# Transformer layer with latent attention, layer norms and ternary-weight feed-forward block

A Trainium2 kernel in raw Bass, and a series of changes to it. Each change is traced through the code, then its result is given.

The kernel runs a software pipeline over NB batches: step s normalises batch s + 2, builds queries and keys for s + 1, runs softmax and attention for s, projects the output of s - 1 and runs the feed-forward block of s - 2. Each engine except sync executes the same grid of eight slots by four segments, with the tasks of `TASKS_A` sharing the PSUM bank `GA` and those of `TASKS_F` sharing `GF`. A setup phase folds the projection weights, rounds `W1` and `W2` to ternary values and builds constants with gpsimd memsets counted by `cst`. All ordering between engines is by hand-written semaphore waits, whose thresholds inside the pipeline are computed from s and the place in the grid. The finished rows pass through the two halves of `ob`, which also serves as the hidden buffer `hf`, and are stored by the sync engine with one semaphore per half.

## The inputs

The reference program's inputs, by name, type and shape:

~~~text
L0_attn_h_t: float32 [16, 512, 256]
L0_attn_W_DQ: float32 [256, 32]
L0_attn_b_DQ: float32 [32]
L0_attn_W_UQ: float32 [32, 1024]
L0_attn_b_UQ: float32 [1024]
L0_attn_W_DKV: float32 [256, 32]
L0_attn_b_DKV: float32 [32]
L0_attn_W_UK: float32 [32, 1024]
L0_attn_b_UK: float32 [1024]
L0_attn_W_UV: float32 [32, 1024]
L0_attn_b_UV: float32 [1024]
L0_attn_W_QR: float32 [32, 256]
L0_attn_b_QR: float32 [256]
L0_attn_W_KR: float32 [256, 32]
L0_attn_b_KR: float32 [32]
L0_attn_W_O: float32 [1024, 256]
L0_attn_b_O: float32 [256]
L0_ffn_W1: float32 [1024, 256]
L0_ffn_b1: float32 [1024]
L0_ffn_W2: float32 [256, 1024]
L0_ffn_b2: float32 [256]
~~~

## The kernel

This version passes the check below.

~~~python
from contextlib import ExitStack
import concourse.bass as bass
from concourse import mybir
F32 = mybir.dt.float32
F32R = mybir.dt.float32r
ALU = mybir.AluOpType
ACT = mybir.ActivationFunctionType
AX = mybir.AxisListType
P = 128
SLOTS, SEGS = 8, 4
TASKS_A = {(0, 0): "X0", (0, 1): "X1", (0, 2): "K", (0, 3): "C", (1, 1): "Q0", (1, 3): "S", (2, 1): "Q1",
           (2, 3): "R1", (3, 1): "Q2", (4, 1): "Q3", (5, 1): "Q4", (5, 3): "V", (6, 1): "Q5", (6, 3): "R0",
           (7, 1): "Q6", (7, 3): "Q7"}
TASKS_F = {(0, 0): "H0", (0, 2): "H1", (1, 0): "H2", (1, 2): "H3", (2, 0): "H4", (2, 2): "H5", (3, 0): "H6",
           (3, 2): "H7", (4, 0): "O0", (4, 2): "Y0", (5, 0): "O1", (5, 2): "Y1", (6, 1): "T0", (6, 2): "Y2",
           (7, 1): "T1", (7, 2): "Y3"}
class Step:
    def __init__(self, s, nb, parity=None):
        self.s, self.full = s, parity is not None
        self.par = parity if self.full else s % 2
        live = lambda b: self.full or 0 <= b < nb
        self.ln, self.qk, self.sm, self.out, self.ffn = (live(s + d) for d in ((2, 1, 0, -1, -2)))
    def has_a(self, task):
        return self.sm if task == "R1" else self.qk
    def has_f(self, task):
        return self.ffn if task[0] in "HY" else self.out
def layer_kernel(nc, x, W_DQ, b_DQ, W_UQ, b_UQ, W_DKV, b_DKV, W_UK, b_UK, W_UV, b_UV, W_QR, b_QR, W_KR, b_KR,
                 W_O, b_O, W1, b1, W2, b2, out):
    NB, S, D = x.shape
    DC = W_DQ.shape[1]
    DR = W_KR.shape[1]
    H = W_QR.shape[1] // DR
    DK = W_UQ.shape[1] // H
    F = W1.shape[0]
    KD = D // P
    NF = F // P
    NT = S // P
    W = DC + DR
    G = 4
    NG = H // G
    KQ = 3 * DC + 2
    SCALE = float(DK + DR) ** -0.5
    MAGIC = 1.5 * 2.0 ** 23
    EPS = 1e-5
    assert (S, D, DC, DR, DK, H) == (512, 256, 32, 32, 128, SLOTS) and NT == SEGS and F == 1024 and NB % 2 == 0
    ctx = ExitStack()
    with ctx:
        def sb(name, shape, dt=F32):
            return ctx.enter_context(nc.sbuf_tensor(name, shape, dt))
        def sem(name):
            return ctx.enter_context(nc.semaphore(name))
        bank = [ctx.enter_context(nc.psum_tensor(n, [P, 512], F32))
                for n in ("bST0", "bST1", "bMX0", "bMX1", "bU", "bL", "bGA", "bGF")]
        ST, MX, U, L, GA, GF = bank[0:2], bank[2:4], bank[4], bank[5], bank[6], bank[7]
        ident = sb("ident", [P, P])
        identr = sb("identr", [P, P], F32R)
        ones32 = sb("ones32", [P, 32])
        neghalf = sb("neghalf", [P, NT])
        headmask = sb("headmask", [P, G])
        wk = sb("wk", [P, KD, P])
        wc = sb("wc", [P, KD, KQ])
        bk = sb("bk", [P, 1])
        bc = sb("bc", [P, 1])
        AQ = sb("AQ", [KQ, H, 2, W], F32R)
        AC = sb("AC", [KQ, H], F32R)
        M = sb("M", [P, NG, D])
        battn = sb("battn", [P, D])
        b2row = sb("b2row", [P, D])
        b1col = sb("b1col", [P, NF])
        w1T = sb("w1T", [P, KD, F], F32R)
        w2T = sb("w2T", [P, NF, D], F32R)
        xln = sb("xln", [P, NT, D])
        xT = sb("xT", [P, KD, S])
        yln = xT[:, :, :].rearrange("p k s -> p (k s)").rearrange("p (t d) -> p t d", t=NT)
        kf = sb("kf", [P, S])
        cq = sb("cq", [P, S], F32R)
        KA = [sb(f"KA{i}", [P, S], F32R) for i in range(2)]
        KB = [sb(f"KB{i}", [P, S], F32R) for i in range(2)]
        V = [sb(f"V{i}", [P, NT, DC]) for i in range(2)]
        QA = sb("QA", [P, H, S], F32R)
        QB = sb("QB", [W + G, H, S], F32R)
        rowmax = sb("rowmax", [P, H, NT])
        const = [sb(f"const{i}", [P, NT, H]) for i in range(2)]
        mfull = sb("mfull", [P, G, NT])
        shift = sb("shift", [P, NT, W + G], F32R)
        E = sb("E", [P, H, NT, S])
        esum = sb("esum", [P, G, S])
        un = sb("un", [P, NG, S])
        x2 = [sb(f"x2_{i}", [P, NT, D]) for i in range(2)]
        stats = sb("stats", [P, NT, 6])
        mv = sb("mv", [P, 2, NT, 2])
        carrier = sb("carrier", [1, 2])
        vareps = sb("vareps", [P, 2, NT])
        rstd = sb("rstd", [P, 2, NT])
        yh = sb("yh", [P, KD, S], F32R)
        yl = sb("yl", [P, KD, S], F32R)
        hh = sb("hh", [P, NF, S], F32R)
        hl = sb("hl", [P, NF, S], F32R)
        ob = sb("ob", [P, 2, D])
        hf = ob[:, :, :].rearrange("p a d -> p (a d)")
        cf = un[0:KQ, 1, :]
        Ef = E[:, :, :, :].rearrange("p h t s -> p (h t s)")
        w1n = Ef[:, 0:2048].rearrange("p (n d) -> p n d", n=NF)
        w2n = Ef[:, 2048:4096].rearrange("p (n f) -> p n f", n=KD)
        wo = Ef[:, 4096:6144].rearrange("p (h n) -> p h n", h=H)
        wuq = Ef[0:DC, 6144:7168]
        wuk = Ef[0:DC, 7168:8192]
        wuv = Ef[0:DC, 8192:9216]
        LQ = Ef[:, 9216:9216 + H * KQ].rearrange("p (h c) -> p h c", h=H)
        RK = Ef[:, 10240:10240 + H * (DC + 1)].rearrange("p (h c) -> p h c", h=H)
        uvT = Ef[:, 10624:10880].rearrange("p (h c) -> p h c", h=H)
        buvb = Ef[:, 11008:12032].rearrange("p (h c) -> p h c", h=H)
        AF = Ef[0:KQ, 12032:12032 + H * (W + 1)].rearrange("p (h c) -> p h c", h=H)
        alr = Ef[0:KQ, 12608:12608 + H * (W + 1)].rearrange("p (h c) -> p h c", h=H)
        colb = Ef[:, 13200:13200 + 3 * H].rearrange("p (k h) -> p k h", k=3)
        ones128 = Ef[:, 13312:13440]
        bot = Ef[:, 13440:13696]
        wabs = Ef[:, 13824:15872]
        gsum = Ef[:, 15900:15902]
        gcol = Ef[:, 15902:15904]
        grec = Ef[:, 15904:15906]
        w_at = sem("w_at")
        w_ff = sem("w_ff")
        memz = sem("memz")
        cst = sem("cst")
        su_pe = sem("su_pe")
        su_dve = sem("su_dve")
        su_act = sem("su_act")
        row_sent = sem("row_sent")
        x_in = sem("x_in")
        xln_done = sem("xln_done")
        ga_full = sem("ga_full")
        ga_free = sem("ga_free")
        gf_full = sem("gf_full")
        gf_free = sem("gf_free")
        k_done = sem("k_done")
        c_done = sem("c_done")
        qh_done = sem("qh_done")
        mx_full = sem("mx_full")
        mx_done = sem("mx_done")
        mf_done = sem("mf_done")
        sh_done = sem("sh_done")
        st_full = sem("st_full")
        e_done = sem("e_done")
        es_done = sem("es_done")
        pv_full = sem("pv_full")
        l_full = sem("l_full")
        rec_done = sem("rec_done")
        un_done = sem("un_done")
        xr_in = sem("xr_in")
        xb_done = sem("xb_done")
        st_done = sem("st_done")
        st2_done = sem("st2_done")
        mv_done = sem("mv_done")
        mv2_done = sem("mv2_done")
        ve_done = sem("ve_done")
        ve2_done = sem("ve2_done")
        rs_done = sem("rs_done")
        rs2_done = sem("rs2_done")
        yln_done = sem("yln_done")
        x2b_done = sem("x2b_done")
        yh_done = sem("yh_done")
        hh_done = sem("hh_done")
        hl_done = sem("hl_done")
        o_sent = [sem(f"o_sent{i}") for i in range(2)]
        def wait(eng, s, value):
            if isinstance(value, int) and value <= 0:
                return
            eng.wait_ge(s, value)
        N_AT = 31
        def a_index(st, task):
            mine = [t for t in TASKS_A.values() if st.has_a(t)].index(task)
            return mine if not st.full and st.s == -1 else st.s * len(TASKS_A) + (len(TASKS_A) - 1) + mine
        def f_index(st, task):
            mine = [t for t in TASKS_F.values() if st.has_f(t)].index(task)
            return mine if not st.full and st.s == 1 else (st.s - 2) * len(TASKS_F) + 4 + mine
        def before(st):
            return Step(st.s - 1, NB, 1 - st.par) if st.full else Step(st.s - 1, NB)
        def f_after_prev(st, task):
            if st.full:
                mine = list(TASKS_F.values()).index(task)
                return (st.s - 3) * len(TASKS_F) + 4 + mine + 1
            p = Step(st.s - 1, NB)
            return f_index(p, task) + 1 if p.has_f(task) else 0
        def steps(eng, body):
            for s in range(-2, 2):
                body(Step(s, NB))
            with eng.Fori(1, NB // 2 - 1) as pair:
                body(Step(pair * 2, NB, 0))
                body(Step(pair * 2 + 1, NB, 1))
            for s in range(NB - 2, NB + 2):
                body(Step(s, NB))
        block = ctx.enter_context(nc.Block())
        @block.sync
        def _(sp):
            def at(dst, src):
                with nc.allow_non_contiguous_dma(reason="short bias columns, once"):
                    sp.dma_start(dst, src).then_inc(w_at, 16)
            sp.wait_ge(memz, 2)
            sp.dma_start(xln[:, :, :], x[0].rearrange("(t p) d -> p t d", p=P)).then_inc(x_in, 16)
            at(wuq, W_UQ)
            at(wuk, W_UK)
            at(wuv, W_UV)
            for j in range(2):
                at(wk[:, :, j * W:j * W + DC], W_DKV.rearrange("(k p) c -> p k c", p=P))
                at(wk[:, :, j * W + DC:(j + 1) * W], W_KR.rearrange("(k p) c -> p k c", p=P))
                at(bk[j * W:j * W + DC, :], b_DKV.rearrange("(c a) -> c a", a=1))
                at(bk[j * W + DC:(j + 1) * W, :], b_KR.rearrange("(c a) -> c a", a=1))
            for j in range(3):
                at(wc[:, :, j * DC:(j + 1) * DC], W_DQ.rearrange("(k p) c -> p k c", p=P))
                at(bc[j * DC:(j + 1) * DC, :], b_DQ.rearrange("(c a) -> c a", a=1))
                at(AF[j * DC:(j + 1) * DC, :, DC:W], W_QR.rearrange("c (h r) -> c h r", h=H))
            for j in range(2):
                at(AF[3 * DC + j:3 * DC + j + 1, :, DC:W], b_QR.rearrange("(a h r) -> a h r", a=1, h=H))
            for j, b in enumerate((b_UQ, b_UK, b_UV)):
                at(colb[:, j, :], b.rearrange("(h p) -> p h", p=P))
            at(wo, W_O.rearrange("(h p) n -> p h n", p=P))
            at(bot, b_O.rearrange("(a n) -> a n", a=1).broadcast_to([P, D]))
            at(w1n, W1.rearrange("(n p) d -> p n d", p=P))
            at(w2n, W2.rearrange("(n p) f -> p n f", p=P))
            at(b1col[:, :], b1.rearrange("(n p) -> p n", p=P))
            at(b2row[:, :], b2.rearrange("(a n) -> a n", a=1).broadcast_to([P, D]))
            sp.wait_ge(su_dve, 9)
            sp.dma_start(AQ[KQ - 1:KQ, :, 0, :].bitcast(F32), alr[KQ - 1:KQ, :, 0:W]).then_inc(row_sent, 16)
            with nc.allow_non_contiguous_dma(reason="eight numbers"):
                sp.dma_start(AC[KQ - 1:KQ, :].bitcast(F32), alr[KQ - 1:KQ, :, W]).then_inc(row_sent, 16)
            def step(st):
                s = st.s
                if st.out:
                    wait(sp, gf_free, f_after_prev(st, "Y3"))
                    b = s - 1
                    sp.dma_start(x2[1 - st.par][:, :, :],
                                 x[bass.ds(b, 1)].rearrange("a (t p) d -> p (a t) d", p=P)).then_inc(xr_in, 16)
                if st.ln and not (not st.full and s == -2):
                    wait(sp, ga_full, a_index(st, "X1") + 1)
                    sp.dma_start(xln[:, :, :],
                                 x[bass.ds(s + 2, 1)].rearrange("a (t p) d -> p (a t) d", p=P)).then_inc(x_in, 16)
                if st.ffn:
                    for t in range(NT):
                        sp.wait_ge(gf_free, f_index(st, f"Y{t}") + 1)
                        sp.dma_start(out[bass.ds(s - 2, 1), t * P:(t + 1) * P, :].rearrange("a p d -> p (a d)"),
                                     ob[:, t % 2, :]).then_inc(o_sent[t % 2], 16)
            steps(sp, step)
            for i in range(2):
                sp.wait_ge(o_sent[i], 16 * NB * NT // 2)
        @block.gpsimd
        def _(pool):
            g = nc.gpsimd
            g.memset(wc[:, :, :], 0.0).then_inc(memz, 1)
            g.memset(bc[:, :], 0.0).then_inc(memz, 1)
            g.memset(ident[:, :], 0.0).then_inc(cst, 1)
            g.memset(headmask[:, :], 0.0).then_inc(cst, 1)
            pool.wait_ge(cst, 2)
            g.affine_select(out=ident[:, :], in_=ident[:, :], compare_op=ALU.not_equal, fill=1.0, base=0,
                            pattern=[[-1, P]], channel_multiplier=1).then_inc(cst, 1)
            g.affine_select(out=headmask[:, :], in_=headmask[:, :], compare_op=ALU.not_equal, fill=1.0, base=-W,
                            pattern=[[-1, G]], channel_multiplier=1).then_inc(cst, 1)
            g.memset(ones32[:, :], 1.0).then_inc(cst, 1)
            g.memset(neghalf[:, :], -0.5).then_inc(cst, 1)
            g.memset(ones128, 1.0).then_inc(cst, 1)
            g.memset(shift[:, :, :].bitcast(F32), 0.0).then_inc(cst, 1)
            def shift_group(b, par, gr, prev_full):
                pool.wait_ge(mx_done, b * H * NT + (gr + 1) * G * NT)
                c = const[par][:, :, gr * G:(gr + 1) * G].rearrange("p t h -> p h t")
                g.tensor_tensor(mfull[:, :, :], rowmax[:, gr * G:(gr + 1) * G, :], c, ALU.add).then_inc(mf_done, 1)
                pool.wait_ge(mf_done, b * NG + gr + 1)
                wait(pool, ga_full, prev_full)
                g.tensor_tensor(shift[:, :, W:W + G].rearrange("p t h -> p h t"), c, mfull[:, :, :],
                                ALU.subtract).then_inc(sh_done, 1)
            def step(st):
                s = st.s
                for h in range(SLOTS):
                    if st.out and h == 0:
                        pool.wait_ge(xr_in, s * 16)
                        g.tensor_tensor(x2[1 - st.par][:, :, :], x2[1 - st.par][:, :, :],
                                        battn[:, None, :].broadcast_to([P, NT, D]), ALU.add).then_inc(xb_done, 1)
                    for t in range(SEGS):
                        if st.sm and h == 2 and t == 2:
                            shift_group(s, st.par, 1, a_index(before(st), "R0") + 1)
                        if st.qk and h == 6 and t == 2:
                            wait(pool, ga_free, a_index(st, "S") + 1)
                            shift_group(s + 1, 1 - st.par, 0, a_index(st, "R1") + 1 if st.sm else 0)
                        if st.ln and h == 4 and t == 2:
                            pool.wait_ge(ve_done, s + 3)
                            g.tensor_tensor(rstd[:, 0, :], vareps[:, 0, :], neghalf[:, :], ALU.pow).then_inc(rs_done, 1)
                        if st.out and h == 5 and t == 2:
                            pool.wait_ge(ve2_done, s)
                            g.tensor_tensor(rstd[:, 1, :], vareps[:, 1, :], neghalf[:, :], ALU.pow).then_inc(rs2_done, 1)
                        if st.out and h == 6 and t == 3:
                            pool.wait_ge(yln_done, s)
                            g.tensor_tensor(x2[1 - st.par][:, :, :], x2[1 - st.par][:, :, :],
                                            b2row[:, None, :].broadcast_to([P, NT, D]), ALU.add).then_inc(x2b_done, 1)
                        if st.sm and t >= 1:
                            pool.wait_ge(e_done, s * H * NT + h * NT + t + 1)
                            if t == 1 and h % G == 0:
                                wait(pool, l_full, s * NG + h // G)
                            if t > 1:
                                pool.wait_ge(es_done, s * 3 * H + 3 * h + t - 1)
                            first = E[:, h, 0, :] if t == 1 else esum[:, h % G, :]
                            g.tensor_tensor(esum[:, h % G, :], first, E[:, h, t, :], ALU.add).then_inc(es_done, 1)
                        task = TASKS_F.get((h, t), "")
                        if st.ffn and task.startswith("H"):
                            f = int(task[1])
                            pool.wait_ge(hh_done, (s - 2) * NF + f + 1)
                            g.tensor_tensor(hl[:, f, :], hf, hh[:, f, :], ALU.subtract).then_inc(hl_done, 1)
            steps(pool, step)
        @block.scalar
        def _(act):
            a = nc.scalar
            act.wait_ge(w_at, 16 * N_AT)
            for j in range(2):
                if j:
                    act.wait_ge(su_act, 1)
                a.activation(wabs, Ef[:, 2048 * j:2048 * (j + 1)], ACT.Abs, accum_out=gsum[:, j:j + 1]).then_inc(su_act, 1)
            def step(st):
                s = st.s
                for h in range(SLOTS):
                    for t in range(SEGS):
                        if st.sm:
                            n = s * H * NT + h * NT + t
                            if t == 0:
                                wait(act, pv_full, (s - 1) * NG * NT + (h // G + 1) * NT)
                                wait(act, es_done, (s - 1) * 3 * H + 3 * h + 3)
                            act.wait_ge(st_full, n + 1)
                            a.activation(E[:, h, t, :], ST[t % 2][:, :], ACT.Exp, scale=SCALE).then_inc(e_done, 1)
                        task = TASKS_A.get((h, t), "")
                        if task and st.has_a(task):
                            n = a_index(st, task)
                            act_a_task(st, task, n)
                        task = TASKS_F.get((h, t), "")
                        if task and st.has_f(task):
                            act_f_task(st, task, f_index(st, task))
            def act_a_task(st, task, n):
                kind = task[0]
                b = st.s + 1
                if kind in "XKCVR":
                    act.wait_ge(ga_full, n + 1)
                if kind == "X":
                    a.activation(xT[:, int(task[1]), :], GA[:, :], ACT.Copy).then_inc(ga_free, 1)
                elif kind == "K":
                    wait(act, k_done, 2 * b)
                    a.activation(kf[:, :], GA[:, :], ACT.Identity, bias=bk[:, 0:1]).then_inc(ga_free, 1)
                elif kind == "C":
                    wait(act, c_done, 2 * b)
                    a.activation(cf, GA[0:KQ, :], ACT.Identity, bias=bc[0:KQ, 0:1]).then_inc(ga_free, 1)
                elif kind == "V":
                    wait(act, pv_full, (st.s) * NG * NT)
                    a.activation(V[1 - st.par][:, :, :].rearrange("p t c -> p (t c)"), GA[:, 0:NT * DC],
                                 ACT.Copy).then_inc(ga_free, 1)
                elif kind == "R":
                    gr = int(task[1])
                    if gr == 1:
                        wait(act, st_full, st.s * H * NT)
                    else:
                        wait(act, st_full, st.s * H * NT + G * NT if st.sm else 0)
                    for j in range(G):
                        last = a.activation(QB[W:W + G, gr * G + j, :], GA[W:W + G, :], ACT.Copy,
                                            scale=headmask[W:W + G, j:j + 1])
                    last.then_inc(ga_free, 1)
                elif kind == "Q":
                    h = int(task[1])
                    act.wait_ge(ga_full, n + 1)
                    if st.sm:
                        wait(act, st_full, st.s * H * NT + (h + 1) * NT)
                        wait(act, mx_full, st.s * H * NT + (h + 1) * NT)
                    a.activation(QA[:, h, :], GA[:, :], ACT.Copy).then_inc(qh_done, 1)
                    a.activation(QB[0:W, h, :], GA[0:W, :], ACT.Copy).then_inc(qh_done, 1)
            def act_f_task(st, task, n):
                kind = task[0]
                if kind == "T":
                    act.wait_ge(gf_full, n + 1)
                    a.activation(yh[:, int(task[1]), :], GF[:, :], ACT.Copy).then_inc(yh_done, 1)
                elif kind == "H":
                    f = int(task[1])
                    act.wait_ge(gf_full, n + 1)
                    wait(act, hl_done, (st.s - 2) * NF + f)
                    if f == 0:
                        for i in range(2):
                            wait(act, o_sent[i], 8 * NT * (st.s - 2))
                    a.activation(hf, GF[:, :], ACT.Relu, bias=b1col[:, f:f + 1]).then_inc(gf_free, 1)
            steps(act, step)
        @block.vector
        def _(dve):
            v = nc.vector
            done = [0]
            def su(ins):
                done[0] += 1
                ins.then_inc(su_dve, 1)
            dve.wait_ge(memz, 2)
            v.memset(bc[3 * DC:3 * DC + 2, :], 1.0)
            for i in range(2):
                v.memset(KB[i][W:W + G, :].bitcast(F32), 1.0)
            dve.wait_ge(cst, 8)
            su(v.tensor_copy(identr[:, :], ident[:, :]))
            dve.wait_ge(w_at, 16 * N_AT)
            dve.wait_ge(su_pe, 1)
            tq = bank[0][:, 0:H * DC].rearrange("p (h c) -> p h c", h=H)
            tk = bank[0][:, H * DC:2 * H * DC].rearrange("p (h c) -> p h c", h=H)
            for j in range(3):
                v.tensor_copy(LQ[:, :, j * DC:(j + 1) * DC], tq)
            for j in range(2):
                v.tensor_copy(LQ[:, :, 3 * DC + j], colb[:, 0, :])
            v.tensor_copy(RK[:, :, 0:DC], tk)
            v.tensor_copy(RK[:, :, DC], colb[:, 1, :])
            v.tensor_copy(uvT, bank[1][:, 0:H * DC].rearrange("p (h c) -> p h c", h=H))
            su(v.tensor_copy(buvb, colb[:, 2, :, None].broadcast_to([P, H, P])))
            dve.wait_ge(su_pe, 2)
            ap = bank[2][0:KQ, 0:H * (DC + 1)].rearrange("p (h c) -> p h c", h=H)
            su(v.tensor_copy(AF[:, :, 0:DC], ap[:, :, 0:DC]))
            su(v.tensor_copy(AF[:, :, W], ap[:, :, DC]))
            dve.wait_ge(su_dve, 4)
            su(v.tensor_copy(AQ[:, :, 0, :], AF[:, :, 0:W]))
            su(v.tensor_copy(AC[:, :], AF[:, :, W]))
            dve.wait_ge(su_dve, 6)
            v.tensor_tensor(alr[:, :, 0:W], AF[:, :, 0:W], AQ[:, :, 0, :], ALU.subtract)
            su(v.tensor_tensor(alr[:, :, W], AF[:, :, W], AC[:, :], ALU.subtract))
            dve.wait_ge(su_dve, 7)
            lo = slice(2 * DC, 3 * DC)
            su(v.tensor_copy(AQ[lo, :, 0, :], alr[lo, :, 0:W]))
            su(v.tensor_copy(AC[lo, :], alr[lo, :, W]))
            dve.wait_ge(su_pe, 3)
            v.tensor_copy(M[:, 0, :], bank[3][:, 0:D])
            v.tensor_copy(M[:, 1, :], bank[3][:, D:2 * D])
            su(v.tensor_tensor(battn[:, :], bank[4][:, 0:D], bot, ALU.add))
            dve.wait_ge(row_sent, 32)
            v.tensor_copy(AQ[:, :, 1, :], AQ[:, :, 0, :])
            dve.wait_ge(su_pe, 4)
            su(v.tensor_scalar(gcol, bank[5][:, 0:2], 1.0 / (F * D), EPS, ALU.mult, ALU.add))
            dve.wait_ge(su_dve, 11)
            su(v.reciprocal(grec, gcol))
            dve.wait_ge(su_dve, 12)
            for j in range(2):
                wj = Ef[:, 2048 * j:2048 * (j + 1)]
                su(v.tensor_scalar(wj, wj, grec[:, j:j + 1], MAGIC, ALU.mult, ALU.add))
                dve.wait_ge(su_dve, done[0])
                su(v.tensor_scalar(wj, wj, -MAGIC, 1.0, ALU.add, ALU.min))
            assert done[0] == 16
            for i in range(8):
                dve.wait_ge(su_pe, 5 + i)
                if i < 4:
                    dst = w1T[:, i // 2, (i % 2) * 512:(i % 2 + 1) * 512]
                else:
                    dst = w2T[:, 2 * (i - 4):2 * (i - 4) + 2, :].rearrange("p n d -> p (n d)")
                su(v.tensor_scalar(dst, bank[i][:, :], -1.0, None, ALU.max))
            def ln_stats(src, which, ready, made, mvd, ved, b):
                ready()
                for t in range(NT):
                    last = v.bn_stats(stats[:, t, :], src[:, t, :])
                last.then_inc(made, 1)
                dve.wait_ge(made, b + 1)
                v.memset(carrier[0:1, which:which + 1], 0.0)
                for t in range(NT):
                    last = v.bn_aggr(mv[:, which, t, :], stats[:, t, :])
                last.then_inc(mvd, 1)
                dve.wait_ge(mvd, b + 1)
                v.tensor_scalar(vareps[:, which, :], mv[:, which, :, 1], EPS, None, ALU.add).then_inc(ved, 1)
            def step(st):
                s = st.s
                for h in range(SLOTS):
                    for t in range(SEGS):
                        task = TASKS_A.get((h, t), "")
                        if task and st.has_a(task):
                            dve_a_task(st, task, a_index(st, task))
                        if (h >= 2 and st.qk) or (h < 2 and st.sm):
                            b, head = (s + 1, h - 2) if h >= 2 else (s, h + 6)
                            if t == 0:
                                wait(dve, mf_done, (b - 1) * NG + head // G + 1)
                            dve.wait_ge(mx_full, b * H * NT + head * NT + t + 1)
                            v.reduce_max(rowmax[:, head, t:t + 1], MX[t % 2][:, :], AX.X).then_inc(mx_done, 1)
                        task = TASKS_F.get((h, t), "")
                        if task and st.has_f(task):
                            dve_f_task(st, task, f_index(st, task))
                        if (h == 2 and st.out) or (h == 6 and st.sm):
                            b, gr = (s - 1, 1) if h == 2 else (s, 0)
                            dve.wait_ge(l_full, b * NG + gr + 1)
                            c = slice(t * P, (t + 1) * P)
                            if t == 0 and gr == 0:
                                wait(dve, gf_full, f_index(st, "O1") + 1 if st.out else 0)
                            if t == 0 and gr == 1 and st.qk:
                                dve.wait_ge(c_done, 2 * (s + 1) + 2)
                            v.reciprocal(un[:, gr, c], L[:, c]).then_inc(rec_done, 1)
                        if (h == 3 and t == 2 and st.out) or (h == 7 and t == 2 and st.sm):
                            b, gr = (s - 1, 1) if h == 3 else (s, 0)
                            dve.wait_ge(pv_full, (b * NG + gr + 1) * NT)
                            dve.wait_ge(rec_done, (b * NG + gr + 1) * 4)
                            v.tensor_tensor(un[:, gr, :], U[:, :], un[:, gr, :], ALU.mult).then_inc(un_done, 1)
                        if st.ln and (h, t) == (4, 1):
                            ln_stats(xln, 0, lambda: dve.wait_ge(x_in, (s + 3) * 16), st_done, mv_done, ve_done, s + 2)
                        if st.ln and (h, t) == (5, 3):
                            dve.wait_ge(rs_done, s + 3)
                            for i in range(NT):
                                last = v.tensor_scalar(xln[:, i, :], xln[:, i, :], mv[:, 0, i, 0:1],
                                                       rstd[:, 0, i:i + 1], ALU.subtract, ALU.mult)
                            last.then_inc(xln_done, 1)
                        if st.out and (h, t) == (5, 1):
                            ln_stats(x2[1 - st.par], 1, lambda: dve.wait_ge(gf_free, f_index(st, "O1") + 1),
                                     st2_done, mv2_done, ve2_done, s - 1)
                        if st.out and (h, t) == (6, 0):
                            dve.wait_ge(rs2_done, s)
                            if st.qk:
                                dve.wait_ge(ga_full, a_index(st, "C") + 1)
                            for i in range(NT):
                                last = v.tensor_scalar(yln[:, i, :], x2[1 - st.par][:, i, :], mv[:, 1, i, 0:1],
                                                       rstd[:, 1, i:i + 1], ALU.subtract, ALU.mult)
                            last.then_inc(yln_done, 1)
            def dve_a_task(st, task, n):
                kind = task[0]
                b, p = st.s + 1, 1 - st.par
                if kind == "K":
                    dve.wait_ge(ga_free, n + 1)
                    wait(dve, st_full, (b - 1) * H * NT)
                    v.tensor_copy(KA[p][:, :], kf[:, :]).then_inc(k_done, 1)
                    dve.wait_ge(k_done, 2 * b + 1)
                    v.tensor_tensor(KB[p][0:W, :], kf[0:W, :], KA[p][0:W, :], ALU.subtract).then_inc(k_done, 1)
                elif kind == "C":
                    dve.wait_ge(ga_free, n + 1)
                    v.tensor_copy(cq[0:KQ, :], cf).then_inc(c_done, 1)
                    dve.wait_ge(c_done, 2 * b + 1)
                    mid = slice(DC, 2 * DC)
                    v.tensor_tensor(cq[mid, :], cf[mid, :], cq[mid, :], ALU.subtract).then_inc(c_done, 1)
                elif kind == "S":
                    dve.wait_ge(ga_full, n + 1)
                    v.tensor_copy(const[p][:, :, :].rearrange("p t h -> p (t h)"), GA[:, 0:NT * H]).then_inc(ga_free, 1)
                elif kind == "Q":
                    h = int(task[1])
                    dve.wait_ge(qh_done, b * 2 * H + 2 * h + 2)
                    v.tensor_tensor(QA[W:2 * W, h, :], GA[W:2 * W, :], QA[W:2 * W, h, :],
                                    ALU.subtract).then_inc(ga_free, 1)
            def dve_f_task(st, task, n):
                kind = task[0]
                if kind == "O":
                    i = int(task[1])
                    dve.wait_ge(gf_full, n + 1)
                    dve.wait_ge(xb_done, st.s)
                    two = x2[1 - st.par][:, 2 * i:2 * i + 2, :].rearrange("p t d -> p (t d)")
                    v.tensor_tensor(two, GF[:, :], two, ALU.add).then_inc(gf_free, 1)
                elif kind == "T":
                    k = int(task[1])
                    dve.wait_ge(yh_done, (st.s - 1) * KD + k + 1)
                    v.tensor_tensor(yl[:, k, :], GF[:, :], yh[:, k, :], ALU.subtract).then_inc(gf_free, 1)
                elif kind == "H":
                    f = int(task[1])
                    dve.wait_ge(gf_free, n + 1)
                    v.tensor_copy(hh[:, f, :], hf).then_inc(hh_done, 1)
                elif kind == "Y":
                    i = int(task[1])
                    dve.wait_ge(gf_full, n + 1)
                    if i == 0:
                        dve.wait_ge(x2b_done, st.s - 1)
                    if i == 0:
                        dve.wait_ge(hl_done, (st.s - 1) * NF)
                    if i >= 2:
                        dve.wait_ge(o_sent[i % 2], 8 * NT * (st.s - 2) + 16)
                    v.tensor_tensor(ob[:, i % 2, :], GF[:, 0:D], x2[st.par][:, i, :], ALU.add).then_inc(gf_free, 1)
            steps(dve, step)
        @block.tensor
        def _(pe):
            mm = nc.tensor.matmul
            tr = nc.tensor.transpose
            pe.wait_ge(cst, 8)
            pe.wait_ge(w_at, 16 * N_AT)
            for j, (w, bk_) in enumerate(((wuq, bank[0]), (wuk, bank[0]), (wuv, bank[1]))):
                for h in range(H):
                    c = (j % 2) * H * DC + h * DC
                    last = tr(bk_[:, c:c + DC], w[:, h * DK:(h + 1) * DK], ident[0:DC, 0:DC])
            last.then_inc(su_pe, 1)
            pe.wait_ge(su_dve, 2)
            for h in range(H):
                last = mm(bank[2][0:KQ, h * (DC + 1):(h + 1) * (DC + 1)], LQ[:, h, :], RK[:, h, :], start=True, stop=True)
            last.then_inc(su_pe, 1)
            for h in range(H):
                r = (h % G) * DC
                mm(bank[3][r:r + DC, (h // G) * D:(h // G + 1) * D], uvT[:, h, :], wo[:, h, :], start=True, stop=True)
            for h in range(H):
                last = mm(bank[4][:, 0:D], buvb[:, h, :], wo[:, h, :], start=(h == 0), stop=(h == H - 1))
            last.then_inc(su_pe, 1)
            pe.wait_ge(su_act, 2)
            mm(bank[5][:, 0:2], ones128, gsum, start=True, stop=True).then_inc(su_pe, 1)
            pe.wait_ge(su_dve, 16)
            for i in range(8):
                for j in range(4):
                    if i < 4:
                        src = w1n[:, (i % 2) * 4 + j, (i // 2) * P:(i // 2 + 1) * P]
                    else:
                        n = 2 * (i - 4) + j // 2
                        src = w2n[:, j % 2, n * P:(n + 1) * P]
                    last = tr(bank[i][:, j * P:(j + 1) * P], src, ident[:, :])
                last.then_inc(su_pe, 1)
            pe.wait_ge(su_dve, 24)
            pe.wait_ge(row_sent, 32)
            def step(st):
                s = st.s
                for h in range(SLOTS):
                    for t in range(SEGS):
                        tok = slice(t * P, (t + 1) * P)
                        if st.sm:
                            n = s * H * NT + h * NT + t
                            if (h, t) == (0, 0):
                                pe.wait_ge(ga_free, a_index(before(st), "R0") + 1)
                            if (h, t) == (G, 0):
                                pe.wait_ge(ga_free, a_index(st, "R1") + 1)
                            wait(pe, e_done, n - 1)
                            mm(ST[t % 2][:, :], KA[st.par][:, tok], QA[:, h, :], start=True, stop=False)
                            mm(ST[t % 2][:, :], KB[st.par][0:W + G, tok], QB[:, h, :], start=False,
                               stop=True).then_inc(st_full, 1)
                        task = TASKS_A.get((h, t), "")
                        if task and st.has_a(task):
                            pe_a_task(st, task, a_index(st, task))
                        if (h >= 2 and st.qk) or (h < 2 and st.sm):
                            b, head, p = (s + 1, h - 2, 1 - st.par) if h >= 2 else (s, h + 6, st.par)
                            if t == 0:
                                src = st if h >= 2 else before(st)
                                pe.wait_ge(ga_free, a_index(src, f"Q{head}") + 1)
                            wait(pe, mx_done, b * H * NT + head * NT + t - 1)
                            mm(MX[t % 2][:, :], QA[:, head, tok], KA[p][:, :], start=True, stop=True).then_inc(mx_full, 1)
                        task = TASKS_F.get((h, t), "")
                        if task and st.has_f(task):
                            pe_f_task(st, task, f_index(st, task))
                        if t == 1 and ((h < G and st.out) or (h >= G and st.sm)):
                            b, gr, p = (s - 1, 1, 1 - st.par) if h < G else (s, 0, st.par)
                            i = h % G
                            if i == 0:
                                pe.wait_ge(e_done, (b * H + (gr + 1) * G) * NT)
                                wait(pe, un_done, b * NG + gr)
                            for j in range(G):
                                r = slice(j * DC, (j + 1) * DC)
                                last = mm(U[r, :], V[p][:, i, :], E[:, gr * G + j, i, :], start=(i == 0),
                                          stop=(i == NT - 1))
                            last.then_inc(pv_full, 1)
                        if t == 2 and ((h == 0 and st.out) or (h == G and st.sm)):
                            b, gr = (s - 1, 1) if h == 0 else (s, 0)
                            pe.wait_ge(es_done, (b * H + (gr + 1) * G) * 3)
                            wait(pe, rec_done, (b * NG + gr) * 4)
                            for j in range(G):
                                r = slice(j * DC, (j + 1) * DC)
                                last = mm(L[r, :], ones32[:, :], esum[:, j, :], start=True, stop=True)
                            last.then_inc(l_full, 1)
            def pe_a_task(st, task, n):
                kind = task[0]
                b, p = st.s + 1, 1 - st.par
                wait(pe, ga_free, n)
                if kind == "X":
                    if task == "X0":
                        pe.wait_ge(xln_done, b + 1)
                    for t in range(NT):
                        last = tr(GA[:, t * P:(t + 1) * P], xln[:, t, int(task[1]) * P:(int(task[1]) + 1) * P], ident[:, :])
                elif kind in "KC":
                    w = wk if kind == "K" else wc
                    for k in range(KD):
                        last = mm(GA[0:(P if kind == "K" else KQ), :], w[:, k, :], xT[:, k, :], start=(k == 0), stop=(k == KD - 1))
                elif kind == "Q":
                    if task == "Q0":
                        pe.wait_ge(c_done, 2 * b + 2)
                    last = mm(GA[:, :], AQ[:, int(task[1]), :, :].rearrange("k a c -> k (a c)"), cq[0:KQ, :], start=True, stop=True)
                elif kind == "S":
                    for t in range(NT):
                        last = mm(GA[:, t * H:(t + 1) * H], cq[0:KQ, t * P:(t + 1) * P], AC[:, :], start=True, stop=True)
                elif kind == "V":
                    for t in range(NT):
                        last = mm(GA[:, t * DC:(t + 1) * DC], kf[0:DC, t * P:(t + 1) * P], ident[0:DC, 0:DC],
                                  start=True, stop=True)
                elif kind == "R":
                    gr = int(task[1])
                    pe.wait_ge(sh_done, (st.s if gr else b) * NG + gr + 1)
                    for t in range(NT):
                        last = mm(GA[0:W + G, t * P:(t + 1) * P], shift[:, t, :], identr[:, :], start=True, stop=True)
                last.then_inc(ga_full, 1)
            def pe_f_task(st, task, n):
                kind = task[0]
                wait(pe, gf_free, n)
                i = int(task[1])
                if kind == "O":
                    if i == 0:
                        pe.wait_ge(un_done, st.s * NG)
                    for t in range(2):
                        q = slice((2 * i + t) * P, (2 * i + t + 1) * P)
                        for gr in range(NG):
                            last = mm(GF[:, t * D:(t + 1) * D], un[:, gr, q], M[:, gr, :], start=(gr == 0), stop=(gr == NG - 1))
                elif kind == "T":
                    if i == 0:
                        pe.wait_ge(yln_done, st.s)
                    for t in range(NT):
                        last = tr(GF[:, t * P:(t + 1) * P], yln[:, t, i * P:(i + 1) * P], ident[:, :])
                elif kind == "H":
                    f = slice(i * P, (i + 1) * P)
                    for k in range(KD):
                        mm(GF[:, :], w1T[:, k, f], yh[:, k, :], start=(k == 0), stop=False)
                        last = mm(GF[:, :], w1T[:, k, f], yl[:, k, :], start=False, stop=(k == KD - 1))
                elif kind == "Y":
                    q = slice(i * P, (i + 1) * P)
                    if i == 0:
                        pe.wait_ge(hl_done, (st.s - 1) * NF)
                    for f in range(NF):
                        mm(GF[:, 0:D], hh[:, f, q], w2T[:, f, :], start=(f == 0), stop=False)
                        last = mm(GF[:, 0:D], hl[:, f, q], w2T[:, f, :], start=False, stop=(f == NF - 1))
                last.then_inc(gf_full, 1)
            steps(pe, step)
_INS = ["L0_attn_h_t", "L0_attn_W_DQ", "L0_attn_b_DQ", "L0_attn_W_UQ", "L0_attn_b_UQ", "L0_attn_W_DKV",
        "L0_attn_b_DKV", "L0_attn_W_UK", "L0_attn_b_UK", "L0_attn_W_UV", "L0_attn_b_UV", "L0_attn_W_QR",
        "L0_attn_b_QR", "L0_attn_W_KR", "L0_attn_b_KR", "L0_attn_W_O", "L0_attn_b_O", "L0_ffn_W1", "L0_ffn_b1",
        "L0_ffn_W2", "L0_ffn_b2"]
def kernel(**inputs):
    import numpy as _np
    import concourse.bacc as _bacc
    from concourse import mybir as _mybir
    from concourse.bass_utils import run_bass_kernel_spmd as _run
    nc = _bacc.Bacc("TRN2", target_bir_lowering=False, num_devices=1)
    arrays, args = {}, []
    for name in _INS:
        a = _np.ascontiguousarray(inputs[name])
        arrays[f"in_{name}"] = a
        args.append(nc.dram_tensor(f"in_{name}", a.shape, _mybir.dt.from_np(a.dtype), kind="ExternalInput").ap())
    shape = inputs["L0_attn_h_t"].shape
    args.append(nc.dram_tensor("out_0", shape, F32, kind="ExternalOutput").ap())
    layer_kernel(nc, *args)
    r = _run(nc, [arrays], core_ids=[0])
    return r.results[0]["out_0"]
~~~

## The check

Each version is built for the chip and then run in the instruction-level simulator with its race detector on. The run must end, and the outputs must be finite and agree with the reference within bounds. A version can fail by a data race (a PSUM bank conflict among them), a semaphore race, a deadlock, NaN or inf, wrong values, a read of memory that it has not written, or a refusal by the build. The simulator fills memory that was never written with NaN and refuses most reads of bytes that still belong to an earlier tile.

## Change 1, to the kernel above

~~~diff
--- before.py
+++ after.py
@@ -162,7 +162,7 @@
         yh_done = sem("yh_done")
         hh_done = sem("hh_done")
         hl_done = sem("hl_done")
-        o_sent = [sem(f"o_sent{i}") for i in range(2)]
+        o_sent = sem("o_sent")
         def wait(eng, s, value):
             if isinstance(value, int) and value <= 0:
                 return
@@ -239,10 +239,9 @@
                     for t in range(NT):
                         sp.wait_ge(gf_free, f_index(st, f"Y{t}") + 1)
                         sp.dma_start(out[bass.ds(s - 2, 1), t * P:(t + 1) * P, :].rearrange("a p d -> p (a d)"),
-                                     ob[:, t % 2, :]).then_inc(o_sent[t % 2], 16)
+                                     ob[:, t % 2, :]).then_inc(o_sent, 16)
             steps(sp, step)
-            for i in range(2):
-                sp.wait_ge(o_sent[i], 16 * NB * NT // 2)
+            sp.wait_ge(o_sent, 16 * NB * NT)
         @block.gpsimd
         def _(pool):
             g = nc.gpsimd
@@ -375,8 +374,7 @@
                     act.wait_ge(gf_full, n + 1)
                     wait(act, hl_done, (st.s - 2) * NF + f)
                     if f == 0:
-                        for i in range(2):
-                            wait(act, o_sent[i], 8 * NT * (st.s - 2))
+                        wait(act, o_sent, 16 * (st.s - 2) * NT)
                     a.activation(hf, GF[:, :], ACT.Relu, bias=b1col[:, f:f + 1]).then_inc(gf_free, 1)
             steps(act, step)
         @block.vector
@@ -550,7 +548,7 @@
                     if i == 0:
                         dve.wait_ge(hl_done, (st.s - 1) * NF)
                     if i >= 2:
-                        dve.wait_ge(o_sent[i % 2], 8 * NT * (st.s - 2) + 16)
+                        dve.wait_ge(o_sent, 16 * ((st.s - 2) * NT + i - 1))
                     v.tensor_tensor(ob[:, i % 2, :], GF[:, 0:D], x2[st.par][:, i, :], ALU.add).then_inc(gf_free, 1)
             steps(dve, step)
         @block.tensor
~~~

The change replaces the two semaphores `o_sent[0]` and `o_sent[1]`, one per half of `ob`, with a single `o_sent` that every output store increments by 16, and rescales all the waits on it. Two things are to be checked: whether the `o_sent` threshold before `Y2` and `Y3` shows that the store from that half of `ob` has landed, and whether the `H0` wait covers every earlier store before `hf` is written.

Before `Y2` the vector engine runs `dve.wait_ge(o_sent, 16 * ((st.s - 2) * NT + i - 1))`. In the first feed-forward step, s = 2, this is 16 and stands for the store of `ob[:, 0, :]` at t = 0. The store at t = 1 adds 16 to the same semaphore, and the sync engine issues it once `gf_free` counts `Y1`, a task that precedes `Y2`. No line makes it wait for the first store.

Both stores can therefore be in flight at the wait. The Trainium skill, "DMA: Bandwidth & Descriptors", states that a transfer's 16 arrives as separate increments from its DMA engines, and that two transfers sharing a semaphore can fill each other's count. Eight engines done with both stores make 16 while the other eight still read `ob[:, 0, :]`, which `Y2` then overwrites. `Y3` at 32 meets the t = 2 store likewise, but later.

The `H0` wait, `16 * (st.s - 2) * NT`, equals all stores of the s - 2 earlier feed-forward steps, and no store of the current step can precede `H0`. It holds; the `Y2` wait is a semaphore race.

Verdict: it fails with a semaphore race.

Result: the version failed with a semaphore race.

~~~text
SemaphoreRace: DVE (I-3316) waits for semaphore $143 o_sent >= 16, which can be met by SP (I-139) (incremented it to 16) and also by SP (I-147) (incremented it to 32): on hardware the wait may pass after either.
~~~

## Change 2, to the kernel above

~~~diff
--- before.py
+++ after.py
@@ -242,7 +242,7 @@
                                      ob[:, t % 2, :]).then_inc(o_sent[t % 2], 16)
             steps(sp, step)
             for i in range(2):
-                sp.wait_ge(o_sent[i], 16 * NB * NT // 2)
+                sp.wait_ge(o_sent[i], 8 * NB * NT + 16)
         @block.gpsimd
         def _(pool):
             g = nc.gpsimd
~~~

The change sets the closing waits of the sync engine on `o_sent[0]` and `o_sent[1]` to `8 * NB * NT + 16`, where they were `16 * NB * NT // 2`. Two things are to be checked: whether the increments that reach each `o_sent[i]` over the whole run add up to the new threshold, and whether the closing waits cover the last store from each half of `ob`.

Only `.then_inc(o_sent[t % 2], 16)` on the output stores adds to these semaphores. A step with `st.ffn` issues four stores: t = 0 and 2 add to `o_sent[0]`, t = 1 and 3 to `o_sent[1]`, so each gains 32. `st.ffn` holds when s - 2 lies in 0 to NB - 1, which the loop and the last four steps give exactly NB times. Each semaphore ends at 32 * NB, which is `8 * NB * NT` with NT = 4. The new threshold is `8 * NB * NT + 16`, one store more than the program contains.

The closing waits stand after `steps(sp, step)`, so every store has been issued by then. With the last store of a half landed, its semaphore stands at 32 * NB, and that full sum is already what covers the store.

The sync engine meets `o_sent[0]` first. It is the only engine that adds to this semaphore, and it has no store left, so the missing 16 can come from nowhere. The sync engine stays at that wait and the run cannot end: a deadlock.

Verdict: it deadlocks.

Result: the version deadlocked.

~~~text
DeadlockException: Deadlock detected!
simulate(): machine quiescent with 5 timeline(s) still parked — deadlock:
  The program has branches, so an instruction said to be still to come may never run.
  Core 0: SP is stuck at I-255 (EventSemaphore, just after kernel.py:241): o_sent0 (Sem143) is 512 and must be >= 528. Everything found on this core that adds to it has run; SP I-251 (DMACopy, kernel.py:241) is the last in program order.
  Core 0: PL is stuck at I-7010 (EventSemaphore, just after kernel.py:305): barrier_Pool_Activation_PE_DVE_SP_gather (Sem96) is 3 and must be >= 4. SP I-7007 (Drain, just after kernel.py:241) would add 1, but comes 2 instructions after I-255, where SP is stuck.
[cut]
~~~

## Change 3, to the kernel above

~~~diff
--- before.py
+++ after.py
@@ -657,8 +657,7 @@
                         last = mm(GA[:, t * H:(t + 1) * H], cq[0:KQ, t * P:(t + 1) * P], AC[:, :], start=True, stop=True)
                 elif kind == "V":
                     for t in range(NT):
-                        last = mm(GA[:, t * DC:(t + 1) * DC], kf[0:DC, t * P:(t + 1) * P], ident[0:DC, 0:DC],
-                                  start=True, stop=True)
+                        last = tr(GA[:, t * DC:(t + 1) * DC], kf[0:DC, t * P:(t + 1) * P], ident[0:DC, 0:DC])
                 elif kind == "R":
                     gr = int(task[1])
                     pe.wait_ge(sh_done, (st.s if gr else b) * NG + gr + 1)
@@ -683,6 +682,7 @@
                         last = tr(GF[:, t * P:(t + 1) * P], yln[:, t, i * P:(i + 1) * P], ident[:, :])
                 elif kind == "H":
                     f = slice(i * P, (i + 1) * P)
+                    wait(pe, hh_done, (st.s - 2) * NF + i)
                     for k in range(KD):
                         mm(GF[:, :], w1T[:, k, f], yh[:, k, :], start=(k == 0), stop=False)
                         last = mm(GF[:, :], w1T[:, k, f], yl[:, k, :], start=False, stop=(k == KD - 1))
~~~

The change produces the `V` task's blocks in `GA` with `tr` in place of `mm` against the identity, and makes the tensor engine wait on `hh_done` before each `H` task. Two things are to be checked: whether `tr` leaves in `GA` the same values and layout that the copy into `V` expects, and whether each `hh_done` threshold can be reached without the vector engine needing that same `H` task first.

The old `V` block was `mm` with stationary operand `kf[0:DC, t * P:(t + 1) * P]` and moving operand `ident[0:DC, 0:DC]`. A matmul computes `lhsT.T @ rhs`, so it wrote the transpose of a 32 by 128 block. `tr` takes the same input and identity, is fp32 throughout, and writes the same 128 by 32 output at `GA[:, t * DC:(t + 1) * DC]`. Four disjoint column blocks accumulate nothing, `last` still carries the `ga_full` increment, and the scalar engine copies `GA[:, 0:NT * DC]` as it stands.

Each `H` task adds one to `hh_done`, in the vector engine's copy into `hh`. Before `H` task i the tensor engine asks for `(st.s - 2) * NF + i`: eight per earlier feed-forward step, plus tasks 0 to i - 1 of this one. At s = 2 and i = 0 that is 0. For i = 1 it needs the copy of `H0`, which needs `H0`'s matmuls and Relu, both two segments earlier.

The copy of task i - 1 stands two segments ahead on the vector engine, and the `mx_full` and `l_full` waits in front of it name matmuls the tensor engine has already issued. Its other waits count its own earlier work, or work of the other engines in its own or earlier grid cells, which rests on nothing the tensor engine issues later. No threshold counts its own task, so every wait is met.

Verdict: it passes the check.

Result: the version passed the check.

## Change 4, on top of change 3

~~~diff
--- before.py
+++ after.py
@@ -557,7 +557,7 @@
         def _(pe):
             mm = nc.tensor.matmul
             tr = nc.tensor.transpose
-            pe.wait_ge(cst, 8)
+            pe.wait_ge(cst, 11)
             pe.wait_ge(w_at, 16 * N_AT)
             for j, (w, bk_) in enumerate(((wuq, bank[0]), (wuk, bank[0]), (wuv, bank[1]))):
                 for h in range(H):
~~~

The change raises the tensor engine's opening wait on `cst` from 8 to 11. Two things are to be checked: whether the increments of `cst` issued on the gpsimd engine add up to at least 11, and whether the vector engine's setup can proceed to its `su_pe` waits and be released from them with the tensor engine's new wait in place.

The gpsimd engine increments `cst` by one at eight places: the memsets of `ident` and `headmask`, the two `affine_select` instructions, and the memsets of `ones32`, `neghalf`, `ones128` and `shift`. No other engine adds to it, and none of the eight stands in a loop. `cst` stops at 8, and `pe.wait_ge(cst, 11)` is short by three for good.

That wait is the first instruction of the tensor engine's program. The vector engine asks only for `cst` at 8, copies `identr`, which brings `su_dve` to 1, and passes its `w_at` wait. It then stops at `dve.wait_ge(su_pe, 1)`. The first `su_pe` increment follows the setup transposes, behind the tensor engine's wait, so it never comes.

The others stop in turn. The sync engine needs `su_dve` at 9 and has 1. The scalar engine finishes its two Abs passes and waits for `ga_full` at 1 in `X0`, which only the tensor engine raises. The gpsimd engine waits for `ve_done` at 1 from the vector engine. All five are parked: a deadlock.

Verdict: it deadlocks.

Result: the version deadlocked.

~~~text
DeadlockException: Deadlock detected!
simulate(): machine quiescent with 31 timeline(s) still parked — deadlock:
  core 0 I-1157: parked on SemWait { wait: SyncWait { sync_type: semaphore, id: 110, ant_name: Some("ga_full"), wait_mode: sem_ge_imm, wait_value: Some(1), wait_reg: None }, receive_overhead_ns: 8 }
  core 0 I-1159: parked on DeviceAcquire { device: Engine { engine: Activation, component: WAIT_STAGE }, role: OTHER, parts: DeviceParts { mask: 65535, mode: 0 } }
  core 0 I-1161: parked on DeviceAcquire { device: Engine { engine: Activation, component: WAIT_STAGE }, role: OTHER, parts: DeviceParts { mask: 65535, mode: 0 } }
  core 0 I-1163: parked on DeviceAcquire { device: Engine { engine: Activation, component: WAIT_STAGE }, role: OTHER, parts: DeviceParts { mask: 65535, mode: 0 } }
[cut]
~~~

## Change 5, to the kernel above

~~~diff
--- before.py
+++ after.py
@@ -373,10 +373,11 @@
                 elif kind == "H":
                     f = int(task[1])
                     act.wait_ge(gf_full, n + 1)
-                    wait(act, hl_done, (st.s - 2) * NF + f)
+                    if f:
+                        act.wait_ge(hl_done, (st.s - 2) * NF + f)
                     if f == 0:
                         for i in range(2):
-                            wait(act, o_sent[i], 8 * NT * (st.s - 2))
+                            act.wait_ge(o_sent[i], 8 * NT * (st.s - 2) + 16)
                     a.activation(hf, GF[:, :], ACT.Relu, bias=b1col[:, f:f + 1]).then_inc(gf_free, 1)
             steps(act, step)
         @block.vector
~~~

The change drops the scalar engine's `hl_done` wait for `H0`, keeps it for the other `H` tasks, and adds 16 to the `H0` thresholds on `o_sent[0]` and `o_sent[1]`. Two things are to be checked: whether at every `H0`, the first included, enough increments of each `o_sent[i]` can arrive beforehand, and whether the last reads of `hf` finish before `H0` writes it again.

The first `H0` runs at s = 2, where the new threshold `8 * NT * (st.s - 2) + 16` is 16 on each `o_sent[i]`. Only the output stores add to these semaphores, and no step before s = 2 has `st.ffn`, so both hold 0. The store for t = 0 waits for `gf_free` at `f_index(st, "Y0") + 1`. With offset 4 and `Y0` at place 9 of `TASKS_F`, that is 14.

`gf_free` stands at 4 then, from `O0`, `O1`, `T0` and `T1` of s = 1. The next increment is the one on `H0`'s own Relu, behind the scalar engine's wait. The scalar engine waits for `o_sent[0]` at 16, the sync engine must store first, and it waits for `gf_free` at 14, which cannot leave 4 without `H0`. The circle is closed.

The dropped `hl_done` wait does no harm. The tensor engine's `Y0` of the preceding feed-forward step waits for `hl_done` at all eight subtractions, each of which follows its `hh` copy. `H0`'s matmuls come after it and raise the `gf_full` that the scalar engine awaits. The deadlock comes from the 16 alone.

Verdict: it deadlocks.

Result: the version deadlocked.

~~~text
DeadlockException: Deadlock detected!
simulate(): machine quiescent with 15 timeline(s) still parked — deadlock:
  Core 0: ACT waits for SP, SP waits for ACT.
  The program has branches, so an instruction said to be still to come may never run.
  Core 0: ACT is stuck at I-1520 (EventSemaphore, just before kernel.py:381): o_sent0 (Sem143) is 0 and must be >= 16. SP I-139 (DMACopy, kernel.py:241) would add 16, but comes 1 instruction after I-7015, where SP is stuck; 11 more instructions would add to it.
  Core 0: SP is stuck at I-7015 (FusedRegOps, just before kernel.py:241): gf_free (Sem113) is 4 and must be >= 14. ACT I-1521 (Activation, kernel.py:381) would add 1, but comes 1 instruction after I-1520, where ACT is stuck; 91 more instructions would add to it.
[cut]
~~~

## Change 6, to the kernel above

~~~diff
--- before.py
+++ after.py
@@ -242,7 +242,7 @@
                                      ob[:, t % 2, :]).then_inc(o_sent[t % 2], 16)
             steps(sp, step)
             for i in range(2):
-                sp.wait_ge(o_sent[i], 16 * NB * NT // 2)
+                sp.wait_ge(o_sent[i], 8 * NB * NT + 16)
         @block.gpsimd
         def _(pool):
             g = nc.gpsimd
@@ -255,8 +255,8 @@
                             pattern=[[-1, P]], channel_multiplier=1).then_inc(cst, 1)
             g.affine_select(out=headmask[:, :], in_=headmask[:, :], compare_op=ALU.not_equal, fill=1.0, base=-W,
                             pattern=[[-1, G]], channel_multiplier=1).then_inc(cst, 1)
-            g.memset(ones32[:, :], 1.0).then_inc(cst, 1)
-            g.memset(neghalf[:, :], -0.5).then_inc(cst, 1)
+            g.memset(ones32[:, :], 1.0).then_inc(o_sent[0], 16)
+            g.memset(neghalf[:, :], -0.5).then_inc(o_sent[1], 16)
             g.memset(ones128, 1.0).then_inc(cst, 1)
             g.memset(shift[:, :, :].bitcast(F32), 0.0).then_inc(cst, 1)
             def shift_group(b, par, gr, prev_full):
@@ -373,10 +373,11 @@
                 elif kind == "H":
                     f = int(task[1])
                     act.wait_ge(gf_full, n + 1)
-                    wait(act, hl_done, (st.s - 2) * NF + f)
+                    if f:
+                        act.wait_ge(hl_done, (st.s - 2) * NF + f)
                     if f == 0:
                         for i in range(2):
-                            wait(act, o_sent[i], 8 * NT * (st.s - 2))
+                            act.wait_ge(o_sent[i], 8 * NT * (st.s - 2) + 16)
                     a.activation(hf, GF[:, :], ACT.Relu, bias=b1col[:, f:f + 1]).then_inc(gf_free, 1)
             steps(act, step)
         @block.vector
@@ -390,7 +391,7 @@
             v.memset(bc[3 * DC:3 * DC + 2, :], 1.0)
             for i in range(2):
                 v.memset(KB[i][W:W + G, :].bitcast(F32), 1.0)
-            dve.wait_ge(cst, 8)
+            dve.wait_ge(cst, 6)
             su(v.tensor_copy(identr[:, :], ident[:, :]))
             dve.wait_ge(w_at, 16 * N_AT)
             dve.wait_ge(su_pe, 1)
@@ -550,14 +551,14 @@
                     if i == 0:
                         dve.wait_ge(hl_done, (st.s - 1) * NF)
                     if i >= 2:
-                        dve.wait_ge(o_sent[i % 2], 8 * NT * (st.s - 2) + 16)
+                        dve.wait_ge(o_sent[i % 2], 8 * NT * (st.s - 2) + 32)
                     v.tensor_tensor(ob[:, i % 2, :], GF[:, 0:D], x2[st.par][:, i, :], ALU.add).then_inc(gf_free, 1)
             steps(dve, step)
         @block.tensor
         def _(pe):
             mm = nc.tensor.matmul
             tr = nc.tensor.transpose
-            pe.wait_ge(cst, 8)
+            pe.wait_ge(cst, 6)
             pe.wait_ge(w_at, 16 * N_AT)
             for j, (w, bk_) in enumerate(((wuq, bank[0]), (wuk, bank[0]), (wuv, bank[1]))):
                 for h in range(H):
~~~

The change moves the increments of the `ones32` and `neghalf` memsets from `cst` to `o_sent[0]` and `o_sent[1]`, 16 each, adjusts the waits on both, and skips `H0`'s `hl_done` wait. Two things are to be checked: whether the `cst` waits at 6 still order `ones32` and `ident` before their readers, and whether each `o_sent[i]` threshold equals the 16 plus the stores it must cover.

`cst` now has six increments: the memsets of `ident` and `headmask`, two `affine_select` instructions, and the memsets of `ones128` and `shift`. A wait at 6 is a wait for all of them, so `ident` is complete before `identr` or any transpose. The `ones32` memset stands ahead of the `shift` memset on gpsimd. The Trainium skill, "GPSIMD Engine Reference", states that each core starts an instruction after finishing its share of the one before, so completion of `shift` on all cores includes `ones32`, read later by the `L` matmuls. `neghalf` is read by gpsimd itself, behind its waits on `ve_done` and `ve2_done`, which the vector engine raises only after its own `cst` wait at 6, and the `neghalf` memset too stands ahead of the `shift` memset.

Each `o_sent[i]` starts with 16 from its memset and gains 32 per feed-forward step. `H0` asks for 32 * (s - 2) + 16: the memset and all earlier stores; at s = 2 the memset alone suffices. `Y2` and `Y3` ask for 16 more, the one store of that half already issued in this step. The end asks for 32 * NB + 16, the full sum.

Without its `hl_done` wait, `H0` still follows the previous step's `Y0` matmuls through `gf_full`, and `Y0` awaited all eight subtractions from `hf`.

Verdict: it passes the check.

Result: the version passed the check.

## Change 7, on top of change 6

~~~diff
--- before.py
+++ after.py
@@ -242,7 +242,7 @@
                                      ob[:, t % 2, :]).then_inc(o_sent[t % 2], 16)
             steps(sp, step)
             for i in range(2):
-                sp.wait_ge(o_sent[i], 8 * NB * NT + 16)
+                sp.wait_ge(o_sent[i], 16 * NB * NT // 2)
         @block.gpsimd
         def _(pool):
             g = nc.gpsimd
~~~

The change sets the sync engine's closing thresholds on `o_sent[0]` and `o_sent[1]` to `16 * NB * NT // 2`, where they were `8 * NB * NT + 16`. Two things are to be checked: whether the closing waits cover the last store from each half of `ob`, given the increments from the `ones32` and `neghalf` memsets, and whether any other wait orders those last stores before the kernel ends.

In the version it starts from, the `ones32` memset adds 16 to `o_sent[0]` and the `neghalf` memset adds 16 to `o_sent[1]`. The stores add 32 per feed-forward step to each, over NB steps, so each semaphore ends at 32 * NB + 16. The new threshold `16 * NB * NT // 2` is 32 * NB. The memset's 16 takes the place of one store, and the store left out is the last of each half: t = 2 and t = 3 at s = NB + 1.

The vector engine's wait before `Y2` in that step is `8 * NT * (st.s - 2) + 32`, which is 32 * (NB - 1) + 32, the same 32 * NB. The t = 2 store is issued only after `Y2`, so the closing wait on `o_sent[0]` is already met before that store starts. `Y3` gives the same for `o_sent[1]`.

The only other waits on these semaphores are at `H0`, and no feed-forward step follows s = NB + 1. Nothing orders the final increment of either semaphore before the program ends, so it can end with output rows unwritten: a semaphore race.

Verdict: it fails with a semaphore race.

Result: the version failed with a semaphore race.

~~~text
SemaphoreRace: The program ends on core 0 but no engine of the core is ordered after these semaphore increments. Wait for each on core 0 before the program ends (a plain Pool drain also waits for Pool's own DMAs):
  semaphore $143 o_sent0: SP (I-251) (incremented it to 528)
  semaphore $144 o_sent1: SP (I-253) (incremented it to 528)
~~~

## Change 8, to the kernel above

~~~diff
--- before.py
+++ after.py
@@ -557,7 +557,7 @@
         def _(pe):
             mm = nc.tensor.matmul
             tr = nc.tensor.transpose
-            pe.wait_ge(cst, 8)
+            pe.wait_ge(cst, 6)
             pe.wait_ge(w_at, 16 * N_AT)
             for j, (w, bk_) in enumerate(((wuq, bank[0]), (wuk, bank[0]), (wuv, bank[1]))):
                 for h in range(H):
~~~

The change lowers the tensor engine's opening wait on `cst` from 8 to 6. Two things are to be checked: whether the `ones128` and `shift` memsets are ordered before the tensor engine's reads of those buffers by some other chain of waits, and whether `cst` at 6 shows that `ident` is complete before the first transposes read it.

The `ones128` and `shift` memsets carry the seventh and eighth increments of `cst`, which the tensor engine no longer awaits. The vector engine still has `dve.wait_ge(cst, 8)`, ahead of the `identr` copy that makes the first `su_dve` increment. The tensor engine runs `pe.wait_ge(su_dve, 2)` before its first setup matmul. Its read of `ones128` against `gsum`, and the later `R` reads of `shift`, stand behind that wait and so behind all eight increments. The `R` task also waits for `sh_done`.

Between `cst` at 6 and that `su_dve` wait the tensor engine runs only transposes of `wuq`, `wuk` and `wuv`, which read `ident` and weights covered by `w_at`. The `affine_select` that finishes `ident` is the third increment, and three more instructions with increments follow it, the last of them the sixth. The Trainium skill, "GPSIMD Engine Reference", states that a core begins an instruction only after its share of the preceding one. All these instructions span 128 partitions, so they complete in issue order, and a count of 6 reaches the `neghalf` memset. `ident` is complete before the first transpose.

Verdict: it passes the check.

Result: the version passed the check.
